# A change to a kernel

A Trainium2 kernel in raw Bass. Each change is traced through the code before it is run; then its result is given, and at the end why.

## The inputs

From the reference program:

~~~python
kernel_name = 'mk_perceiver_d1_seqx_r4_e4efa0'
~~~

The reference program's inputs, by name, type and shape:

~~~text
x: float32 [8, 64, 256]
ctx_1024: float32 [8, 1024, 256]
L0_xattn_Wq: float32 [256, 1024]
L0_xattn_Wkv: float32 [256, 2048]
L0_xattn_Wo: float32 [1024, 256]
L0_xattn_ln1_w: float32 [256]
L0_xattn_ln1_b: float32 [256]
L0_xattn_ln2_w: float32 [256]
L0_xattn_ln2_b: float32 [256]
L0_attn_norm_w: float32 [256]
L0_attn_norm_b: float32 [256]
L0_attn_W_in: float32 [256, 1024]
L0_attn_conv_w: float32 [512, 4]
L0_attn_conv_b: float32 [512]
L0_attn_x_proj_w: float32 [512, 33]
L0_attn_dt_w: float32 [512]
L0_attn_dt_b: float32 [512]
L0_attn_A_log: float32 [512, 16]
L0_attn_D: float32 [512]
L0_attn_W_out: float32 [512, 256]
L0_ffn_combine_weights: float32 [2048, 8]
L0_ffn_top_idx: int32 [512, 8]
L0_ffn_W1: float32 [8, 256, 1024]
L0_ffn_b1: float32 [8, 1024]
L0_ffn_W2: float32 [8, 1024, 256]
L0_ffn_b2: float32 [8, 256]
~~~

## The kernel

This version passes the check below. Parts that the changes do not touch are left out, as marked.

~~~python
from contextlib import ExitStack
import concourse.bass as bass
from concourse import mybir
F32 = mybir.dt.float32
F32R = mybir.dt.float32r
BF16 = mybir.dt.bfloat16
I32 = mybir.dt.int32
ALU = mybir.AluOpType
ACT = mybir.ActivationFunctionType
X = mybir.AxisListType.X
ds = bass.ds
P = 128
EPS = 1e-5
def perceiver_kernel(nc, x, ctx_in, Wq, Wkv, Wo, ln1_w, ln1_b, ln2_w, ln2_b,
                     norm_w, norm_b, W_in, conv_w, conv_b, x_proj_w, dt_w, dt_b, A_log, D_skip, W_out,
                     combine_w, top_idx, W1, b1, W2, b2, out):
    B, L, C = x.shape
    S = ctx_in.shape[1]
# ... lines 19 to 21 left out
    CK = C // P
    SJ = S // P
    T = B * L
    TT = T // P
    BP = P // L
    DI = conv_w.shape[0]
    DT = DI // P
    TAPS = conv_w.shape[1]
    NS = A_log.shape[1]
# ... lines 31 to 38 stand in the diff
    assert HP == MISC and C == 2 * P and P == 2 * L and SJ == 8 and TT * P == T == 512
    top = ExitStack()
    with top:
        def sem(name):
            return top.enter_context(nc.semaphore(name))
        def sb(stack, name, shape, dt=F32):
            return stack.enter_context(nc.sbuf_tensor(name, shape, dt))
        def row(v):
            return v.rearrange("(a d) -> a d", a=1)
        ident = sb(top, "ident", [P, P])
        x1 = sb(top, "x1", [P, TT, C])
        q_t = sb(top, "q_t", [P, HP, T])
        psum = top.enter_context(nc.psum_tensor("psum", [P, 8, 512], F32))
# ... lines 52 to 105 left out
        mam = ExitStack()
        room = q_t[:].rearrange("p h t -> p (h t)")
        used = [0]
        def part(*shape):
            size = 1
            for n in shape:
                size *= n
            view = room[:, used[0]:used[0] + size]
            used[0] += size
            return view.rearrange("p (a b) -> p a b", b=shape[-1])
        win = part(CK, 2 * DI)
        wout = part(DT, C)
        wxp = part(DT, NX)
        convw = part(DT, TAPS)
# ... lines 120 to 142 stand in the diff
        trstd = sb(mam, "trstd", [P, TT])
# ... lines 144 to 184 stand in the diff
            "s_id", "s_pstat", "s_pln", "s_platt", "s_pevac", "s_pq", "s_pqe", "s_pwk", "s_pwke", "s_plo"))
        s_cst, s_cmv, s_cvar, s_crs, s_cnm, s_csh, s_cz, s_cw, s_cn, s_khi, s_klo, s_qcur = (sem(n) for n in (
            "s_cst", "s_cmv", "s_cvar", "s_crs", "s_cnm", "s_csh", "s_cz", "s_cw", "s_cn", "s_khi", "s_klo",
            "s_qcur"))
        s_misc, s_mhi, s_mlo = sem("s_misc"), sem("s_mhi"), sem("s_mlo")
        s_latl, s_latm = sem("s_latl"), sem("s_latm")
        (s_lg, s_mx, s_nb, s_exp, s_expl, s_tA, s_tB, s_tC, s_hA, s_hB, s_hC, s_lA, s_lB, s_lC,
         s_den, s_rd, s_pv, s_y, s_yt, s_yte, s_o, s_oe) = (sem(n) for n in (
             "s_lg", "s_mx", "s_nb", "s_exp", "s_expl", "s_tA", "s_tB", "s_tC", "s_hA", "s_hB", "s_hC",
             "s_lA", "s_lB", "s_lC", "s_den", "s_rd", "s_pv", "s_y", "s_yt", "s_yte", "s_o", "s_oe"))
        s_wo, s_woe = sem("s_wo"), sem("s_woe")
        (m_stat, m_ln, m_xt, m_xte, m_xz, m_xze, m_zz, m_conv, m_xc, m_dbc, m_dhi, m_dlo, m_dt0, m_dtu, m_dta,
         m_dtx, m_sel, m_aneg, m_b, m_bs, m_c, m_dec, m_z0, m_drv, m_scan, m_rd, m_acc, m_y, m_out) = (
# ... lines 198 to 206 stand in the diff
            if hp >= n:
                return b, slot, hp - n
            if isinstance(b, int) and b == 0:
                return None
            return b - 1, 1 - slot, hp - n + HP
        def apart(eng):
            eng.sem_inc(s_apart, 1)
        def misc_count(b, m):
            return MISC * b + m + 1
        def misc_dst(slot, m, hi):
# ... lines 217 to 220 left out
            return (kvt_hi if hi else kvt_lo)[slot][:, k, h * 512:(h + 1) * 512]
        def misc_src(m):
            return MB.rearrange("p (a l) -> p a l", l=L) if m < 4 else MB
        def all_steps(loops, body, drain):
            body(0, 0, True, None)
            with loops.Fori(0, B // 2 - 1) as p:
                body(2 * p + 1, 1, True, None)
# ... lines 228 to 233 stand in the diff
            sp.dma_start(x_lat[:], x.rearrange("b l c -> l b c")).then_inc(ld_xlat, 16)
            sp.dma_start(ctx_nat[:], ctx_in[0].rearrange("(p j) c -> p j c", j=SJ)).then_inc(ld_ctx, 16)
            for i, v in enumerate((ln2_w, ln2_b)):
                sp.dma_start(ln2wb[:, i, :], row(v).to_broadcast((L, C))).then_inc(ld_vec2, 16)
            wkv = Wkv.rearrange("(k p) n -> p k n", p=P)
            sp.dma_start(wk_nat[:], wkv[:, :, 0:INNER]).then_inc(ld_wk, 16)
            for i, v in enumerate((ln1_w, ln1_b)):
                sp.dma_start(ln1wb[:, i, :], row(v).to_broadcast((P, C))).then_inc(ld_vec, 16)
            sp.dma_start(wq_sb[:], Wq.rearrange("(k p) n -> p k n", p=P)).then_inc(ld_wq, 16)
            sp.dma_start(wv[:], wkv[:, :, INNER:2 * INNER]).then_inc(ld_wvo, 16)
            sp.dma_start(wo[:], Wo.rearrange("(h p) n -> p h n", p=P)).then_inc(ld_wvo, 16)
            sp.dma_start(x1[:], x.rearrange("(t b) l c -> (b l) t c", b=BP)).then_inc(ld_wvo, 16)
            with sp.Fori(1, B) as b:
                sp.wait_ge(s_misc, MISC * b)
                sp.wait_ge(s_klo, b)
                sp.dma_start(ctx_nat[:], ctx_in[ds(b, 1)].rearrange("a (p j) c -> p (a j) c", j=SJ))\
                    .then_inc(ld_ctx, 16)
            sp.wait_ge(s_qcur, B)
            sp.dma_start(win[:], W_in.rearrange("(k p) n -> p k n", p=P)).then_inc(ld_mam, 16)
            sp.dma_start(wout[:], W_out.rearrange("(k p) n -> p k n", p=P)).then_inc(ld_mam, 16)
            sp.dma_start(wxp[:], x_proj_w.rearrange("(k p) n -> p k n", p=P)).then_inc(ld_mam, 16)
            sp.dma_start(convw[:], conv_w.rearrange("(k p) n -> p k n", p=P)).then_inc(ld_mam, 16)
            with nc.allow_non_contiguous_dma(reason="four short vectors"):
                for i, v in enumerate((conv_b, dt_w, dt_b, D_skip)):
                    sp.dma_start(dvec[:, i, :], v.rearrange("(k p) -> p k", p=P)).then_inc(ld_mam, 16)
# ... lines 259 to 281 stand in the diff
            done = [0]
            def link(ins):
                done[0] += 1
                ins.then_inc(s_pool, 1)
                pool.wait_ge(s_pool, done[0])
            link(pool.memset(ident[:], 0.0))
            pool.affine_select(out=ident[:], in_=ident[:], compare_op=ALU.not_equal, fill=1.0, base=0,
                               pattern=[[-1, P]], channel_multiplier=1).then_inc(s_id, 1)
# ... lines 290 to 300 left out
            def context(b, slot):
# ... lines 302 to 314 left out
                shape = (P, SJ // 2, C)
# ... lines 316 to 331 left out
            pool.tensor_tensor(lat_lo[:], x_lat[:], lat_hi[:].bitcast(F32), ALU.subtract).then_inc(s_plat, 1)
# ... lines 333 to 338 left out
            pool.wait_ge(s_woe, B // 2)
            link(pool.memset(thalf[:], -0.5))
            link(pool.memset(xpad[:], 0.0))
            pool.tensor_scalar(ident_r[:], ident[0:NX, 0:NX], 1.0, 0.0, ALU.mult, ALU.add).then_inc(m_sel, 1)
            pool.wait_ge(m_stat, 1)
            pool.tensor_scalar(tvar[:], tmv[:, :, 1], 1.0, EPS, ALU.mult, ALU.add)
# ... lines 345 to 365 stand in the diff
        @block.vector
        def _(dve):
            done = [0]
            def link(ins):
                done[0] += 1
                ins.then_inc(s_dve, 1)
                dve.wait_ge(s_dve, done[0])
# ... lines 373 to 472 left out
            def drain(b, slot, pair):
                step(b, slot, 0, False, False, pair)
                for hp in (1, 2, 3):
                    p3 = back(b, slot, hp, 3)
                    if p3[0] is not b:
                        dve.wait_ge(s_yt, count(p3[0], p3[2]))
                        dve.tensor_copy(y_t[:], OC[:, 0:C].rearrange("p (k m) -> p k m", k=CK)).then_inc(s_yte, 1)
                    if hp == 3:
                        dve.wait_ge(s_wo, pair + 1)
                        dve.tensor_tensor(x1[:, ds(pair, 1), :], x1[:, ds(pair, 1), :], MB[:, 0:C].unsqueeze(1),
# ... lines 483 to 490 stand in the diff
                    last = dve.tensor_scalar(dst[:, t, :], x1[:, t, :], tmv[:, t, 0:1], rstd[:, t:t + 1],
                                             ALU.subtract, ALU.mult)
            link(last)
            dve.wait_ge(ld_mam, 16 * 11)
            link(dve.tensor_tensor(xn[:], xn[:], nwb[:, 0:1, :].to_broadcast((P, TT, C)), ALU.mult))
            dve.tensor_tensor(xn[:], xn[:], nwb[:, 1:2, :].to_broadcast((P, TT, C)), ALU.add).then_inc(m_ln, 1)
            dve.wait_ge(m_xt, 1)
            link(dve.tensor_copy(xn_t[:], LG))
            dve.sem_inc(m_xte, 1)
            for d in range(DT):
                dve.wait_ge(m_xze, d + 1)
                o = conv[:, d, :].rearrange("p (b l) -> p b l", l=L)
                link(dve.tensor_scalar(o, xpad[:, d, :, 0:L], convw[:, d, 0:1], dvec[:, 0, d:d + 1],
                                       ALU.mult, ALU.add))
                for k in range(1, TAPS):
                    ins = dve.scalar_tensor_tensor(out=o, in0=xpad[:, d, :, k:k + L], scalar=convw[:, d, k:k + 1],
                                                   in1=o, op0=ALU.mult, op1=ALU.add)
# ... lines 508 to 519 stand in the diff
            dve.tensor_tensor(dtx[:], dts[:], xc[:], ALU.mult).then_inc(m_dtx, 1)
            for n in range(NS):
                i = n % 2
                dve.wait_ge(m_z0, n + 1)
                dve.wait_ge(m_drv, n + 1)
                flat = "p a b -> p (a b)"
                dve.tensor_tensor_scan(state[i][:].rearrange(flat), dec[i][:].rearrange(flat),
                                       drive[i][:].rearrange(flat), 0.0, ALU.mult, ALU.add).then_inc(m_scan, 1)
                dve.wait_ge(m_scan, n + 1)
# ... lines 529 to 533 left out
            dve.wait_ge(m_acc, NS)
# ... lines 535 to 537 left out
            dve.tensor_tensor(conv[:], conv[:], zs[:], ALU.mult).then_inc(m_y, 1)
            for t in range(TT):
                dve.wait_ge(m_y, 2 + t)
                link(dve.tensor_tensor(mres[:, t, :], mres[:, t, :], psum[:, 4 + t, 0:C], ALU.add))
                dve.tensor_tensor(x1[:, t, :], x1[:, t, :], mres[:, t, :], ALU.add).then_inc(m_out, 1)
            dve.wait_ge(m_out, TT)
            stats(x1, fstat, fmv, TT).then_inc(f_stat, 1)
            dve.wait_ge(f_rs, 1)
# ... lines 546 to 587 stand in the diff
                act.wait_ge(s_pwk, g + 1)
                act.activation(wk_t[:, 2 * g:2 * g + 2, :], TP[g % 2].rearrange("p (a c) -> p a c", c=C), ACT.Copy)\
                    .then_inc(s_pwke, 1)
            act.wait_ge(s_pevac, 1)
            act.activation(latt_hi[:], LG, ACT.Copy).then_inc(s_pevac, 1)
            for t in range(HP):
                act.wait_ge(s_pq, t + 1)
                act.activation(q_t[:, t, :], psum[:, 4 + t % 2, :], ACT.Copy).then_inc(s_pqe, 1)
            act.wait_ge(s_pqe, HP)
            act.activation(q_cur[:], q_t[:, :, 0:L], ACT.Copy).then_inc(s_qcur, 1)
# ... lines 598 to 602 left out
            def tail_hi(part, now):
                b, slot, hp = now
                u = hp % 2
                turned, high, where, t0, t1 = {"A": (s_tA, s_hA, TP[0], 0, 4), "B": (s_tB, s_hB, TP[1], 4, 8),
# ... lines 607 to 612 left out
            def mean_value(now):
# ... lines 614 to 616 left out
                before = back(b, slot, hp, 1)
# ... lines 618 to 626 left out
            def step(b, slot, hp, live, more, pair):
# ... lines 628 to 635 left out
                if live:
                    act.wait_ge(s_nb, count(b, hp))
                    act.activation(prob[:], LG.rearrange("p a n -> p (a n)"), ACT.Exp,
                                   bias=nbias[slot][:, hp:hp + 1], scale=SCALE,
# ... lines 640 to 642 left out
                    act.activation(prob_lat[hp % 2][:], LAT[:, hp * L:(hp + 1) * L], ACT.Exp,
                                   bias=nbias[slot][:, hp:hp + 1], scale=SCALE,
# ... lines 645 to 661 left out
            act.wait_ge(ld_mam, 16 * 11)
            act.activation(a_neg[:], a_neg[:], ACT.Exp).then_inc(m_aneg, 1)
            act.wait_ge(m_aneg, 1)
            act.activation(a_neg[:], a_neg[:], ACT.Copy, scale=-1.0).then_inc(m_aneg, 1)
            act.wait_ge(m_ln, 1)
            for t in range(2 * DT):
                act.wait_ge(m_xz, t + 1)
                if t < DT:
                    act.activation(xpad[:, t, :, TAPS - 1:], psum[:, t % 2, :].rearrange("p (b l) -> p b l", l=L),
# ... lines 671 to 676 stand in the diff
            act.wait_ge(m_dbc, 1)
            act.activation(dbc_hi[:], psum[0:NX, 2, :], ACT.Copy).then_inc(m_dhi, 1)
            for d in range(DT):
                act.wait_ge(m_dtu, d + 1)
                act.activation(read[0][:, d, :], state[0][:, d, :], ACT.Abs).then_inc(s_act, 1)
            for d in range(DT):
                act.wait_ge(s_act, d + 1)
                act.activation(read[0][:, d, :], read[0][:, d, :], ACT.Exp, scale=-1.0).then_inc(s_act, 1)
            for d in range(DT):
                act.wait_ge(s_act, DT + d + 1)
                act.activation(read[1][:, d, :], read[0][:, d, :], ACT.Ln, bias=1.0).then_inc(m_dta, 1)
            act.wait_ge(m_dtx, 1)
            for n in range(NS):
# ... lines 690 to 693 left out
                act.activation(bmat[i][:], psum[:, 4 + 3 * i, :], ACT.Copy).then_inc(m_bs, 1)
                if n >= 2:
                    act.wait_ge(m_scan, n - 1)
# ... lines 697 to 710 stand in the diff
            pe.wait_ge(ld_wk, 16)
            for g in range(HP // 2):
                if g >= 2:
                    pe.wait_ge(s_pwke, g - 1)
                for a in range(2):
                    for k in range(CK):
                        last = pe.transpose(TP[g % 2][:, (2 * a + k) * P:(2 * a + k + 1) * P],
                                            wk_nat[:, k, (2 * g + a) * P:(2 * g + a + 1) * P], ident[:])
# ... lines 719 to 778 left out
            def turn(now, part):
# ... lines 780 to 786 left out
                before = back(b, slot, hp, 1)
# ... lines 788 to 794 left out
            def times_rows(now):
# ... lines 796 to 799 left out
                before = back(b, slot, hp, 1)
# ... lines 801 to 811 left out
            def turn_value(now):
                b, slot, hp = now
                pe.wait_ge(s_y, count(b, hp))
                before = back(b, slot, hp, 1)
# ... lines 816 to 876 left out
            for k in range(CK):
                for t in range(TT):
                    last = pe.transpose(psum[:, k, t * P:(t + 1) * P], xn[:, t, k * P:(k + 1) * P], ident[:])
            last.then_inc(m_xt, 1)
            pe.wait_ge(m_xte, 1)
            for t in range(2 * DT):
                if t >= 2:
                    pe.wait_ge(m_xze, t - 1)
                for k in range(CK):
# ... lines 886 to 895 stand in the diff
                same = ident_r[:, r:r + 1].to_broadcast((NX, P))
                pe.matmul(where, same, dbc_hi[:], start=True, stop=False)
                return pe.matmul(where, same, dbc_lo[:], start=False, stop=True)
            spread(psum[:, 3, :], 0).then_inc(m_dt0, 1)
            pe.wait_ge(m_xze, 2 * DT)
            pe.wait_ge(m_dtx, 1)
            def spread_in(n):
                if n >= 2:
                    pe.wait_ge(m_bs, n - 1)
                spread(psum[:, 4 + 3 * (n % 2), :], 1 + n).then_inc(m_b, 1)
            def spread_out(n):
# ... lines 907 to 912 stand in the diff
            for n in range(NS):
                if n + 2 < NS:
                    spread_in(n + 2)
                pe.wait_ge(m_rd, n + 1)
                for d in range(DT):
                    last = pe.matmul(psum[:, d, :], ident[:], read[n % 2][:, d, :], start=(n == 0),
                                     stop=(n == NS - 1))
# ... lines 920 to 979 stand in the diff
        'L0_attn_W_out', 'L0_ffn_combine_weights', 'L0_ffn_top_idx', 'L0_ffn_W1', 'L0_ffn_b1', 'L0_ffn_W2',
        'L0_ffn_b2']
_OUTS = [((8, 64, 256), 'float32')]
def kernel(**inputs):
# ... lines 984 to 989 left out
    for name in _INS:
        a = _np.ascontiguousarray(inputs[name])
        arrays[f"in_{name}_dram"] = a
        args.append(nc.dram_tensor(f"in_{name}_dram", a.shape, _mybir.dt.from_np(a.dtype), kind="ExternalInput").ap())
    for i, (shape, dtype) in enumerate(_OUTS):
        dt = _mybir.dt.from_np(_np.dtype(dtype))
        args.append(nc.dram_tensor(f"out_{i}_dram", shape, dt, kind="ExternalOutput").ap())
# ... lines 997 to 1000 left out
~~~

## The check

Each version is built for the chip and then run in the instruction-level simulator with its race detector on. The run must end, and the outputs must be finite and agree with the reference within bounds. A version can fail by a data race, a semaphore race, a deadlock, NaN or inf, wrong values, a read of memory that it has not written, or a refusal by the build. The simulator fills memory that was never written with NaN and refuses most reads of bytes that still belong to an earlier tile. The race detector takes semaphore waits and drains, with what follows from them, as order. Queue order serves between TensorE's matmuls and transposes, except in the row-tile case below; on another engine it does not order a compute instruction's write after an earlier compute instruction's read, whatever the distance. It also counts as data races, when nothing orders them, two engines on one PSUM bank and 32-partition quadrant, reads included; two matmuls from different row tiles of one tiling mode into one bank and quadrant; and two Pool instructions in which different Q7 cores both read or both write the same 16 partitions, the cores being counted from each operand's start partition. A wait on an engine's compute instruction covers its earlier compute instructions. Most reads of SBUF or PSUM bytes last written under another tensor's name are refused, padding included.

## Change 1, to the kernel above

~~~diff
--- before.py
+++ after.py
@@ -31,8 +31,10 @@
     NX = x_proj_w.shape[1]
     E, _, FF = W1.shape
     FT = FF // P
-    SLOTS = top_idx.shape[0]
-    SC = SLOTS // P
+    SC = top_idx.shape[0] // P
+    RING = 4
+    EG = E // RING
+    ROUNDS = T // P
     SCALE = float(DH) ** -0.5
     GT = 4
     MISC = 8
@@ -120,23 +122,32 @@
         dvec = part(4, DT)
         a_neg = part(DT, NS)
         nwb = part(2, C)
+        idx_rows = part(3, SC * E)
+        pick = sb(mam, "pick", [P, TT, E, P], F32R)
+        w1, w2 = [sb(mam, "w1_0", [P, CK, FF])], [sb(mam, "w2_0", [P, FT, C])]
+        onehot = sb(mam, "onehot", [P, SC * E, P], BF16)
+        onetile = sb(mam, "onetile", [P, SC * E, TT], BF16)
+        place_f = sb(mam, "place_f", [P, SC * E])
+        tile_f = sb(mam, "tile_f", [P, SC * E])
+        iota_i = sb(mam, "iota_i", [P, P], I32)
+        iota_f = sb(mam, "iota_f", [P, P])
+        before = sb(mam, "before", [P, P], BF16)
+        ones = sb(mam, "ones", [P, P], BF16)
+        valid = sb(mam, "valid", [P, TT, E], BF16)
+        slot_of = sb(mam, "slot_of", [P, TT, E])
+        most = sb(mam, "most", [P, 1])
+        most_i = sb(mam, "most_i", [P, 1], I32)
+        comb = sb(mam, "comb", [P, TT, E])
+        coef = sb(mam, "coef", [P, TT, E])
+        coef_hl = sb(mam, "coef_hl", [P, TT, E, 2], F32R)
+        b1_rows = sb(mam, "b1_rows", [E * FT, P])
+        b1_t = sb(mam, "b1_t", [P, E * FT])
         mres = sb(mam, "mres", [P, TT, C])
-        xn = sb(mam, "xn", [P, TT, C])
-        xn_t = sb(mam, "xn_t", [P, CK, T])
-        xpad = sb(mam, "xpad", [P, DT, B, L + TAPS - 1])
         conv = sb(mam, "conv", [P, DT, T])
-        xc = sb(mam, "xc", [P, DT, T])
-        zs = sb(mam, "zs", [P, DT, T])
-        dts = sb(mam, "dts", [P, DT, T])
-        dtx = sb(mam, "dtx", [P, DT, T])
         ident_r = sb(mam, "ident_r", [NX, NX], F32R)
         dbc_hi = sb(mam, "dbc_hi", [NX, T], F32R)
         dbc_lo = sb(mam, "dbc_lo", [NX, T], F32R)
         bmat = [sb(mam, f"bmat{i}", [P, T]) for i in range(2)]
-        dec = [sb(mam, f"dec{i}", [P, DT, T]) for i in range(2)]
-        drive = [sb(mam, f"drive{i}", [P, DT, T]) for i in range(2)]
-        state = [sb(mam, f"state{i}", [P, DT, T]) for i in range(2)]
-        read = [sb(mam, f"read{i}", [P, DT, T]) for i in range(2)]
         tstat = sb(mam, "tstat", [P, TT, 6])
         tmv = sb(mam, "tmv", [P, TT, 2])
         tvar = sb(mam, "tvar", [P, TT])
@@ -144,41 +155,58 @@
         tvar2 = sb(mam, "tvar2", [P, TT])
         trstd2 = sb(mam, "trstd2", [P, TT])
         thalf = sb(mam, "thalf", [P, TT])
+        front = ExitStack()
+        xn = sb(front, "xn", [P, TT, C])
+        xn_t = sb(front, "xn_t", [P, CK, T])
+        xpad = sb(front, "xpad", [P, DT, B, L + TAPS - 1])
+        front.close()
+        w1.append(sb(mam, "w1_1", [P, CK, FF]))
+        w2.append(sb(mam, "w2_1", [P, FT, C]))
+        sb(mam, "rest_of_front", [P, DT * B * (L + TAPS - 1) + TT * C + CK * T - CK * FF - FT * C])
+        steps = ExitStack()
+        dec = [sb(steps, f"dec{i}", [P, DT, T]) for i in range(2)]
+        drive = [sb(steps, f"drive{i}", [P, DT, T]) for i in range(2)]
+        steps.close()
+        for i in (2, 3):
+            w1.append(sb(mam, f"w1_{i}", [P, CK, FF]))
+            w2.append(sb(mam, f"w2_{i}", [P, FT, C]))
+        res = ExitStack()
+        read = [sb(res, f"read{i}", [P, DT, T]) for i in range(2)]
+        state = [sb(res, f"state{i}", [P, DT, T]) for i in range(2)]
+        res.close()
+        pick_t = sb(mam, "pick_t", [P, E, T], F32R)
+        xg_t = sb(mam, "xg_t", [P, CK, E, P])
+        hid = sb(mam, "hid", [P, FT, P])
+        acc_t = sb(mam, "acc_t", [P, CK, T])
+        oper = ExitStack()
+        dts = sb(oper, "dts", [P, DT, T])
+        dtx = sb(oper, "dtx", [P, DT, T])
+        xc = sb(oper, "xc", [P, DT, T])
+        zs = sb(oper, "zs", [P, DT, T])
+        oper.close()
+        coef_t = sb(mam, "coef_t", [E, T])
+        b2_sb = sb(mam, "b2_sb", [E, C])
+        coef_slot = sb(mam, "coef_slot", [P, E])
+        o_s = sb(mam, "o_s", [P, C])
+        o_hi = sb(mam, "o_hi", [P, C], F32R)
+        o_lo = sb(mam, "o_lo", [P, C], F32R)
+        f_nat = sb(mam, "f_nat", [P, TT, C])
+        f_hi = sb(mam, "f_hi", [P, TT, C], F32R)
+        f_lo = sb(mam, "f_lo", [P, TT, C], F32R)
+        res_nat = sb(mam, "res_nat", [P, TT, C])
+        fstat = sb(mam, "fstat", [P, TT, 6])
+        fmv = sb(mam, "fmv", [P, TT, 2])
+        fvar = sb(mam, "fvar", [P, TT])
+        frstd = sb(mam, "frstd", [P, TT])
+        fhalf = sb(mam, "fhalf", [P, TT])
         mam.close()
-        ffn = ExitStack()
-        w1 = [sb(ffn, f"w1_{i}", [P, CK, FF]) for i in range(2)]
-        w2 = [sb(ffn, f"w2_{i}", [P, FT, C]) for i in range(2)]
-        hid = sb(ffn, "hid", [P, FT, T])
-        f_nat = sb(ffn, "f_nat", [P, TT, C])
-        f_t = sb(ffn, "f_t", [P, CK, T])
-        acc = sb(ffn, "acc", [P, TT, C])
-        b1_rows = sb(ffn, "b1_rows", [E * FT, P])
-        b1_t = sb(ffn, "b1_t", [P, E * FT])
-        b2_sb = sb(ffn, "b2_sb", [E, C])
-        idx_i = sb(ffn, "idx_i", [P, SC, E], I32)
-        idx_f = sb(ffn, "idx_f", [P, SC, E])
-        iota_i = sb(ffn, "iota_i", [P, T], I32)
-        iota_f = sb(ffn, "iota_f", [P, T])
-        onehot = [sb(ffn, f"onehot{i}", [P, SC, T], BF16) for i in range(2)]
-        ones = sb(ffn, "ones", [P, 2], BF16)
-        comb = sb(ffn, "comb", [P, TT, E])
-        coef = sb(ffn, "coef", [P, TT, E])
-        coef_t = sb(ffn, "coef_t", [E, T])
-        fstat = sb(ffn, "fstat", [P, TT, 6])
-        fmv = sb(ffn, "fmv", [P, TT, 2])
-        fvar = sb(ffn, "fvar", [P, TT])
-        frstd = sb(ffn, "frstd", [P, TT])
-        fnm = sb(ffn, "fnm", [P, TT])
-        fshift = sb(ffn, "fshift", [P, TT])
-        fhalf = sb(ffn, "fhalf", [P, TT])
-        ffn.close()
         LG, TP, PV, LAT, OC, MB = psum[:, 0:2, :], [psum[:, 2, :], psum[:, 3, :]], psum[:, 4, 0:C], \
             psum[:, 5, :], psum[:, 6, :], psum[:, 7, :]
         ld_xlat, ld_vec, ld_wq, ld_wk, ld_wvo, ld_ctx = (sem(n) for n in (
             "ld_xlat", "ld_vec", "ld_wq", "ld_wk", "ld_wvo", "ld_ctx"))
         ld_vec2 = sem("ld_vec2")
-        ld_mam, ld_ffn, ld_out = sem("ld_mam"), sem("ld_ffn"), sem("ld_out")
-        ld_e = [sem(f"ld_e{i}") for i in range(2)]
+        ld_mam, ld_idx, ld_comb, ld_b2, ld_out = (sem(n) for n in ("ld_mam", "ld_idx", "ld_comb", "ld_b2", "ld_out"))
+        ld_e = [sem(f"ld_e{i}") for i in range(RING)]
         s_dve, s_pool, s_act, s_pe = sem("s_dve"), sem("s_pool"), sem("s_act"), sem("s_pe")
         s_apart, s_psc, s_plat, m_rs, f_rs = (sem(n) for n in ("s_apart", "s_psc", "s_plat", "m_rs", "f_rs"))
         s_id, s_pstat, s_pln, s_platt, s_pevac, s_pq, s_pqe, s_pwk, s_pwke, s_plo = (sem(n) for n in (
@@ -198,9 +226,11 @@
             sem("m_" + n) for n in (
                 "stat ln xt xte xz xze zz conv xc dbc dhi dlo dt0 dtu dta dtx sel aneg b bs c dec z0 drv scan rd "
                 "acc y out").split())
-        (f_stat, f_ln, f_x, f_xe, f_b1, f_cast, f_iota, f_oh, f_cnt, f_coef, f_ct, f_cte, f_b2, f_h, f_he, f_o,
-         f_oe, f_done) = (sem("f_" + n) for n in (
-             "stat ln x xe b1 cast iota oh cnt coef ct cte b2 h he o oe done").split())
+        r_idx, r_tab, r_oh, r_cnt, r_val, r_pre, r_pos, r_b1, r_b1e = (sem("r_" + n) for n in (
+            "idx tab oh cnt val pre pos b1 b1e").split())
+        (f_stat, f_ln, f_hi_done, f_lo_done, f_hl, f_ct, f_cte, f_pick, f_turn, f_turned, f_cs, f_cse, f_gat, f_gate,
+         f_h, f_he, f_o, f_os, f_oh, f_ol, f_sc, f_sce, f_b2, f_shift, f_all, f_fin, f_done) = (sem("f_" + n) for n in (
+             "stat ln hi lo hl ct cte pick turn turned cs cse gat gate h he o os oh ol sc sce b2 shift all fin done").split())
         def count(b, hp):
             return HP * b + hp + 1
         def back(b, slot, hp, n):
@@ -228,6 +258,12 @@
                 body(2 * p + 2, 0, True, p)
             body(B - 1, 1, False, None)
             drain(B, 0, B // 2 - 1)
+        def further_rounds(eng, do_round):
+            eng.wait_ge(r_pos, 2)
+            longest = eng.value_load(most_i[0:1, 0:1], min_val=0, max_val=T)
+            with eng.If(longest > P):
+                with eng.Fori(1, ROUNDS) as r:
+                    do_round(r)
         block = top.enter_context(nc.Block())
         @block.sync
         def _(sp):
@@ -259,23 +295,34 @@
             sp.dma_start(a_neg[:], A_log.rearrange("(k p) n -> p k n", p=P)).then_inc(ld_mam, 16)
             for i, v in enumerate((norm_w, norm_b)):
                 sp.dma_start(nwb[:, i, :], row(v).to_broadcast((P, C))).then_inc(ld_mam, 16)
-            sp.wait_ge(m_out, TT)
-            sp.dma_start(idx_i[:], top_idx.rearrange("(j p) e -> p j e", p=P)).then_inc(ld_ffn, 16)
-            sp.dma_start(comb[:], combine_w[0:T, :].rearrange("(t p) e -> p t e", p=P)).then_inc(ld_ffn, 16)
-            sp.dma_start(b1_rows[:], b1.rearrange("e (f p) -> (e f) p", p=P)).then_inc(ld_ffn, 16)
-            sp.dma_start(b2_sb[:], b2).then_inc(ld_ffn, 16)
+            with nc.allow_non_contiguous_dma(reason="a short table"):
+                sp.dma_start(idx_rows[:, 0, :].bitcast(I32).rearrange("p (j e) -> p j e", e=E),
+                             top_idx.rearrange("(j p) e -> p j e", p=P)).then_inc(ld_idx, 16)
             def load_expert(e, i):
                 sp.dma_start(w1[i][:], W1[ds(e, 1)].rearrange("a (k p) n -> p (a k) n", p=P)).then_inc(ld_e[i], 16)
                 sp.dma_start(w2[i][:], W2[ds(e, 1)].rearrange("a (k p) n -> p (a k) n", p=P)).then_inc(ld_e[i], 16)
+            sp.wait_ge(s_woe, B // 2)
+            sp.dma_start(comb[:], combine_w[0:T, :].rearrange("(t p) e -> p t e", p=P)).then_inc(ld_comb, 16)
+            sp.dma_start(b1_rows[:], b1.rearrange("e (f p) -> (e f) p", p=P)).then_inc(ld_comb, 16)
             load_expert(0, 0)
+            sp.wait_ge(m_conv, DT)
             load_expert(1, 1)
-            with sp.Fori(1, E // 2) as q:
-                for i in range(2):
-                    sp.wait_ge(f_o, TT * (2 * q - 1 + i))
-                    load_expert(2 * q + i, i)
+            sp.wait_ge(m_scan, NS)
+            load_expert(2, 2)
+            load_expert(3, 3)
+            sp.wait_ge(m_y, 1)
+            sp.dma_start(b2_sb[:], b2).then_inc(ld_b2, 16)
+            for e in range(RING, E):
+                sp.wait_ge(f_o, e - RING + 1)
+                load_expert(e, e % RING)
+            def more_loads(r):
+                for e in range(E):
+                    sp.wait_ge(f_o, E * r + e - RING + 1)
+                    load_expert(e, e % RING)
+            further_rounds(sp, more_loads)
             for t in range(TT):
                 sp.wait_ge(f_done, t + 1)
-                sp.dma_start(out.rearrange("(t b) l c -> t (b l) c", b=BP)[t], acc[:, t, :]).then_inc(ld_out, 16)
+                sp.dma_start(out.rearrange("(t b) l c -> t (b l) c", b=BP)[t], res_nat[:, t, :]).then_inc(ld_out, 16)
             sp.wait_ge(ld_out, 16 * TT)
         @block.gpsimd
         def _(pool):
@@ -345,21 +392,28 @@
             link(pool.tensor_scalar(tvar2[:], tmv[:, :, 1], 1.0 + EPS, EPS * EPS, ALU.mult, ALU.add))
             pool.tensor_tensor(trstd[:], tvar[:], thalf[:], ALU.pow)
             pool.tensor_tensor(trstd2[:], tvar2[:], thalf[:], ALU.pow).then_inc(m_rs, 1)
+            link(pool.memset(ones[:], 1.0))
+            link(pool.affine_select(out=before[:], in_=ones[:], compare_op=ALU.is_ge, fill=0.0, base=0,
+                                    pattern=[[1, P]], channel_multiplier=-1))
+            link(pool.iota(iota_i[:], pattern=[[1, P]], base=0, channel_multiplier=0))
+            link(pool.tensor_copy(iota_f[:], iota_i[:]))
+            pool.sem_inc(r_tab, 1)
+            pool.wait_ge(r_pos, 2)
+            link(pool.tensor_scalar(coef_hl[:, :, :, 0], coef[:], 1.0, 0.0, ALU.mult, ALU.add))
+            pool.tensor_tensor(coef_hl[:, :, :, 1], coef[:], coef_hl[:, :, :, 0].bitcast(F32), ALU.subtract)\
+                .then_inc(f_hl, 1)
             for n in range(NS):
                 i = n % 2
-                pool.wait_ge(m_dec, n + 1)
-                pool.memset(dec[i][:].rearrange("p a (b l) -> p (a b) l", l=L)[:, :, 0:1], 0.0).then_inc(m_z0, 1)
                 pool.wait_ge(m_bs, n + 1)
                 pool.wait_ge(m_dtx, 1)
                 if n >= 2:
                     pool.wait_ge(m_scan, n - 1)
                 pool.tensor_tensor(drive[i][:], dtx[:], bmat[i][:].unsqueeze(1).to_broadcast((P, DT, T)),
                                    ALU.mult).then_inc(m_drv, 1)
+                pool.wait_ge(m_dec, n + 1)
+                pool.memset(dec[i][:].rearrange("p a (b l) -> p (a b) l", l=L)[:, :, 0:1], 0.0).then_inc(m_z0, 1)
             pool.wait_ge(m_out, TT)
             link(pool.memset(fhalf[:], -0.5))
-            link(pool.memset(ones[:], 1.0))
-            link(pool.iota(iota_i[:], pattern=[[1, T]], base=0, channel_multiplier=0))
-            pool.sem_inc(f_iota, 1)
             pool.wait_ge(f_stat, 1)
             link(pool.tensor_scalar(fvar[:], fmv[:, :, 1], 1.0, EPS, ALU.mult, ALU.add))
             pool.tensor_tensor(frstd[:], fvar[:], fhalf[:], ALU.pow).then_inc(f_rs, 1)
@@ -483,8 +537,20 @@
                                           ALU.add).then_inc(s_woe, 1)
             dve.wait_ge(ld_wvo, 48)
             all_steps(dve, body, drain)
+            dve.wait_ge(ld_idx, 16)
+            index = idx_rows[:].bitcast(I32)
+            dve.tensor_scalar(index[:, 1, :], index[:, 0, :], P - 1, None, ALU.bitwise_and)
+            link(dve.tensor_scalar(index[:, 2, :], index[:, 0, :], P.bit_length() - 1, None, ALU.arith_shift_right))
             dve.wait_ge(s_woe, B // 2)
+            dve.tensor_copy(place_f[:], index[:, 1, :])
+            dve.tensor_copy(tile_f[:], index[:, 2, :]).then_inc(r_idx, 1)
             stats(x1, tstat, tmv, TT).then_inc(m_stat, 1)
+            dve.wait_ge(r_tab, 1)
+            dve.wait_ge(r_idx, 1)
+            dve.tensor_tensor(onetile[:], iota_f[:, 0:TT].unsqueeze(1).to_broadcast((P, SC * E, TT)),
+                              tile_f[:].unsqueeze(2).to_broadcast((P, SC * E, TT)), ALU.is_equal)
+            dve.tensor_tensor(onehot[:], iota_f[:].unsqueeze(1).to_broadcast((P, SC * E, P)),
+                              place_f[:].unsqueeze(2).to_broadcast((P, SC * E, P)), ALU.is_equal).then_inc(r_oh, 1)
             dve.wait_ge(m_rs, 1)
             for rstd, dst in ((trstd2, xn), (trstd, mres)):
                 for t in range(TT):
@@ -508,12 +574,37 @@
                     if k < TAPS - 1:
                         link(ins)
                 ins.then_inc(m_conv, 1)
+            dve.wait_ge(r_cnt, 1)
+            counts = psum[:, 7, 0:TT * E].rearrange("p (e t) -> p t e", t=TT)
+            dve.tensor_scalar(valid[:], counts, 1.0, None, ALU.min).then_inc(r_val, 1)
+            dve.wait_ge(ld_comb, 32)
+            dve.tensor_tensor(coef[:], counts, comb[:], ALU.mult).then_inc(r_val, 1)
             dve.wait_ge(m_dhi, 1)
             dve.tensor_tensor(dbc_lo[:], psum[0:NX, 2, :], dbc_hi[:].bitcast(F32), ALU.subtract).then_inc(m_dlo, 1)
+            dve.wait_ge(r_pre, 1)
+            link(dve.tensor_tensor(slot_of[:], psum[:, 7, 64:64 + TT * E].rearrange("p (t e) -> p t e", e=E),
+                                   valid[:], ALU.mult))
+            dve.tensor_scalar(slot_of[:], slot_of[:], 1.0, None, ALU.subtract).then_inc(r_pos, 1)
+            link(dve.tensor_reduce(most[:], psum[:, 7, 128:128 + E], X, ALU.max))
+            dve.tensor_copy(most_i[:], most[:]).then_inc(r_pos, 1)
             dve.wait_ge(m_dt0, 1)
             for d in range(DT):
                 dve.tensor_scalar(state[0][:, d, :], psum[:, 3, :], dvec[:, 1, d:d + 1], dvec[:, 2, d:d + 1],
                                   ALU.mult, ALU.add).then_inc(m_dtu, 1)
+            def picks(r):
+                if not isinstance(r, int):
+                    dve.wait_ge(f_cs, r)
+                    dve.wait_ge(f_gat, EG * CK * r)
+                    apart(dve)
+                    dve.tensor_scalar(slot_of[:], slot_of[:], -float(P), None, ALU.add).then_inc(f_shift, 1)
+                    dve.wait_ge(f_shift, r)
+                    apart(dve)
+                dve.tensor_tensor(pick[:].rearrange("p t e s -> p (t e) s"),
+                                  iota_f[:].unsqueeze(1).to_broadcast((P, TT * E, P)),
+                                  slot_of[:].rearrange("p t e -> p (t e)").unsqueeze(2).to_broadcast((P, TT * E, P)),
+                                  ALU.is_equal).then_inc(f_pick, 1)
+            dve.wait_ge(r_pos, 2)
+            picks(0)
             dve.wait_ge(m_dta, DT)
             link(dve.scalar_tensor_tensor(out=dts[:], in0=state[0][:], scalar=0.0, in1=read[1][:],
                                           op0=ALU.max, op1=ALU.add))
@@ -546,42 +637,43 @@
             for t in range(TT):
                 last = dve.tensor_scalar(f_nat[:, t, :], x1[:, t, :], fmv[:, t, 0:1], frstd[:, t:t + 1],
                                          ALU.subtract, ALU.mult)
-            last.then_inc(f_ln, 1)
-            dve.wait_ge(ld_ffn, 64)
-            dve.tensor_copy(idx_f[:], idx_i[:]).then_inc(f_cast, 1)
-            dve.wait_ge(f_iota, 1)
-            dve.tensor_copy(iota_f[:], iota_i[:]).then_inc(f_cast, 1)
-            dve.wait_ge(f_cast, 2)
-            for e in range(E):
-                if e >= 2:
-                    dve.wait_ge(f_cnt, e - 1)
-                for j in range(SC):
-                    last = dve.tensor_scalar(onehot[e % 2][:, j, :], iota_f[:], idx_f[:, j, e:e + 1], None,
-                                             ALU.is_equal)
-                last.then_inc(f_oh, 1)
-            dve.wait_ge(f_cnt, E)
-            dve.tensor_tensor(coef[:], psum[:, 4, 0:TT * E].rearrange("p (e t) -> p t e", t=TT), comb[:], ALU.mult)\
-                .then_inc(f_coef, 1)
-            dve.wait_ge(f_x, 1)
-            dve.tensor_copy(f_t[:], LG).then_inc(f_xe, 1)
-            dve.wait_ge(f_b1, 1)
-            dve.tensor_copy(b1_t[:], psum[:, 5, 0:E * FT]).then_inc(f_xe, 1)
-            dve.wait_ge(f_ct, 1)
-            dve.tensor_copy(coef_t[:], psum[0:E, 6, :]).then_inc(f_cte, 1)
+                last.then_inc(f_ln, 1)
             for t in range(TT):
-                dve.wait_ge(f_b2, t + 1)
-                dve.tensor_tensor(acc[:, t, :], x1[:, t, :], psum[:, 4 + t, 0:C], ALU.add).then_inc(f_oe, 1)
-            with dve.Fori(0, E // 2) as q:
-                for i in range(2):
-                    for t in range(TT):
-                        dve.wait_ge(f_o, TT * (2 * q + i) + t + 1)
-                        dve.wait_ge(f_oe, TT * (2 * q + i + 1) )
-                        dve.scalar_tensor_tensor(out=acc[:, t, :], in0=psum[:, 4 + t, 0:C],
-                                                 scalar=coef[:, t, ds(2 * q + i, 1)], in1=acc[:, t, :],
-                                                 op0=ALU.mult, op1=ALU.add).then_inc(f_oe, 1)
+                dve.wait_ge(f_hi_done, t + 1)
+                dve.tensor_tensor(f_lo[:, t, :], f_nat[:, t, :], f_hi[:, t, :].bitcast(F32), ALU.subtract)\
+                    .then_inc(f_lo_done, 1)
+            for k in range(CK):
+                dve.wait_ge(f_b2, k + 1)
+                dve.tensor_copy(acc_t[:, k, :], psum[:, 6 + k, :]).then_inc(f_sce, 1)
+            def expert_round(r):
+                dve.wait_ge(f_cs, r + 1)
+                apart(dve)
+                dve.tensor_reduce(coef_slot[:], psum[:, 4, 0:2 * E].rearrange("p (e h) -> p e h", h=2), X, ALU.add)\
+                    .then_inc(f_cse, 1)
+                dve.wait_ge(f_cse, r + 1)
+                apart(dve)
+                with dve.Fori(0, EG) as q:
+                    for i in range(RING):
+                        e = E * r + RING * q + i
+                        dve.wait_ge(f_o, e + 1)
+                        dve.tensor_scalar(o_s[:], psum[:, 4 + i % 2, 0:C], coef_slot[:, ds(RING * q + i, 1)], None,
+                                          ALU.mult).then_inc(f_os, 1)
+                        dve.wait_ge(f_oh, e + 1)
+                        dve.tensor_tensor(o_lo[:], o_s[:], o_hi[:].bitcast(F32), ALU.subtract).then_inc(f_ol, 1)
+                    dve.wait_ge(f_sc, EG * r + q + 1)
+                    dve.wait_ge(f_sce, CK * (EG * r + q + 1))
+                    for k in range(CK):
+                        dve.tensor_tensor(acc_t[:, k, :], acc_t[:, k, :], psum[:, 6 + k, :], ALU.add)\
+                            .then_inc(f_sce, 1)
+            expert_round(0)
+            def next_round(r):
+                picks(r)
+                expert_round(r)
+            further_rounds(dve, next_round)
+            dve.sem_inc(f_all, ROUNDS)
             for t in range(TT):
-                dve.wait_ge(f_oe, TT * E + t + 1)
-                dve.sem_inc(f_done, 1)
+                dve.wait_ge(f_fin, t + 1)
+                dve.tensor_tensor(res_nat[:, t, :], x1[:, t, :], psum[:, t, 0:C], ALU.add).then_inc(f_done, 1)
         @block.scalar
         def _(act):
             for g in range(HP // 2):
@@ -671,6 +763,8 @@
                                    ACT.Copy).then_inc(m_xze, 1)
                 else:
                     act.activation(zs[:, t - DT, :], psum[:, t % 2, :], ACT.Silu).then_inc(m_xze, 1)
+            act.wait_ge(r_b1, 1)
+            act.activation(b1_t[:], psum[:, 6, 0:E * FT], ACT.Copy).then_inc(r_b1e, 1)
             for d in range(DT):
                 act.wait_ge(m_conv, d + 1)
                 act.activation(xc[:, d, :], conv[:, d, :], ACT.Silu).then_inc(m_xc, 1)
@@ -697,14 +791,39 @@
                 for d in range(DT):
                     last = act.activation(dec[i][:, d, :], dts[:, d, :], ACT.Exp, scale=a_neg[:, d, n:n + 1])
                 last.then_inc(m_dec, 1)
-            act.wait_ge(f_xe, 2)
-            with act.Fori(0, E // 2) as q:
-                for i in range(2):
-                    e = 2 * q + i
-                    for f in range(FT):
-                        act.wait_ge(f_h, FT * e + f + 1)
-                        act.activation(hid[:, f, :], psum[:, f % 4, :], ACT.Gelu_apprx_tanh,
-                                       bias=b1_t[:, ds(FT * e + f, 1)]).then_inc(f_he, 1)
+            def turned(r, half):
+                for e in range(half * RING, (half + 1) * RING):
+                    act.wait_ge(f_turn, E * r + e + 1)
+                    act.activation(pick_t[:, e, :], psum[:, 4 + e % RING, :], ACT.Copy).then_inc(f_turned, 1)
+            def expert_round(r):
+                for g in range(EG):
+                    for k in range(CK):
+                        act.wait_ge(f_gat, CK * EG * r + CK * g + k + 1)
+                        act.activation(xg_t[:, k, g * RING:(g + 1) * RING, :],
+                                       psum[:, CK * g + k, :].rearrange("p (e s) -> p e s", s=P), ACT.Copy)\
+                            .then_inc(f_gate, 1)
+                with act.Fori(0, EG) as q:
+                    for i in range(RING):
+                        e = E * r + RING * q + i
+                        for f in range(FT):
+                            act.wait_ge(f_h, FT * e + f + 1)
+                            act.activation(hid[:, f, :], psum[:, f % 4, 0:P], ACT.Gelu_apprx_tanh,
+                                           bias=b1_t[:, ds(FT * (RING * q + i) + f, 1)]).then_inc(f_he, 1)
+                        act.wait_ge(f_os, e + 1)
+                        act.activation(o_hi[:], o_s[:], ACT.Copy).then_inc(f_oh, 1)
+            turned(0, 0)
+            turned(0, 1)
+            act.wait_ge(f_ct, 1)
+            act.activation(coef_t[:], psum[0:E, 5, :], ACT.Copy).then_inc(f_cte, 1)
+            for t in range(TT):
+                act.wait_ge(f_ln, t + 1)
+                act.activation(f_hi[:, t, :], f_nat[:, t, :], ACT.Copy).then_inc(f_hi_done, 1)
+            expert_round(0)
+            def next_round(r):
+                turned(r, 0)
+                turned(r, 1)
+                expert_round(r)
+            further_rounds(act, next_round)
         @block.tensor
         def _(pe):
             pe.wait_ge(s_id, 1)
@@ -886,10 +1005,28 @@
                     last = pe.matmul(psum[:, t % 2, :], win[:, k, t * P:(t + 1) * P], xn_t[:, k, :],
                                      start=(k == 0), stop=(k == CK - 1))
                 last.then_inc(m_xz, 1)
+            pe.wait_ge(ld_comb, 32)
+            pe.transpose(psum[:, 6, 0:E * FT], b1_rows[:], ident[0:E * FT, 0:E * FT]).then_inc(r_b1, 1)
+            pe.wait_ge(r_oh, 1)
+            for e in range(E):
+                for j in range(SC):
+                    last = pe.matmul(psum[:, 7, e * TT:(e + 1) * TT], onehot[:, j * E + e, :],
+                                     onetile[:, j * E + e, :], start=(j == 0), stop=(j == SC - 1))
+            last.then_inc(r_cnt, 1)
             for d in range(DT):
                 pe.wait_ge(m_xc, d + 1)
                 last = pe.matmul(psum[0:NX, 2, :], wxp[:, d, :], xc[:, d, :], start=(d == 0), stop=(d == DT - 1))
             last.then_inc(m_dbc, 1)
+            pe.wait_ge(r_val, 2)
+            upto = psum[:, 7, 64:64 + TT * E].rearrange("p (t e) -> p t e", e=E)
+            pe.matmul(upto, before[:], valid[:], start=True, stop=False)
+            for t in range(TT - 1):
+                pe.matmul(upto[:, t + 1:, :], ones[:], valid[:, t:t + 1, :].to_broadcast((P, TT - 1 - t, E)),
+                          start=False, stop=(t == TT - 2))
+            for t in range(TT):
+                last = pe.matmul(psum[:, 7, 128:128 + E], ones[:], valid[:, t, :], start=(t == 0),
+                                 stop=(t == TT - 1))
+            last.then_inc(r_pre, 1)
             pe.wait_ge(m_dlo, 1)
             pe.wait_ge(m_sel, 1)
             def spread(where, r):
@@ -907,6 +1044,8 @@
                 if n >= 2:
                     pe.wait_ge(m_rd, n - 1)
                 spread(psum[:, 5 + n % 2, :], 1 + NS + n).then_inc(m_c, 1)
+            pe.wait_ge(r_pos, 2)
+            pe.wait_ge(r_b1e, 1)
             for n in range(2):
                 spread_in(n)
                 spread_out(n)
@@ -920,60 +1059,103 @@
                 last.then_inc(m_acc, 1)
                 if n + 2 < NS:
                     spread_out(n + 2)
+            def turn_picks(r, half):
+                for e in range(half * RING, (half + 1) * RING):
+                    if half == 1:
+                        pe.wait_ge(f_turned, E * r + e - RING + 1)
+                    for t in range(TT):
+                        last = pe.transpose(psum[:, 4 + e % RING, t * P:(t + 1) * P], pick[:, t, e, :].bitcast(F32),
+                                            ident[:])
+                    last.then_inc(f_turn, 1)
+            pe.wait_ge(f_pick, 1)
+            pe.wait_ge(m_bs, NS)
+            pe.wait_ge(m_rd, NS)
+            turn_picks(0, 0)
             pe.wait_ge(m_y, 1)
             for t in range(TT):
+                pe.wait_ge(f_turned, t + 1)
                 for d in range(DT):
                     last = pe.matmul(psum[:, 4 + t, 0:C], conv[:, d, t * P:(t + 1) * P], wout[:, d, :],
                                      start=(d == 0), stop=(d == DT - 1))
                 last.then_inc(m_y, 1)
+            def slot_weights(r):
+                pe.wait_ge(f_hl, 1)
+                pe.wait_ge(f_turned, E * r + RING + 1)
+                for e in range(E):
+                    for t in range(TT):
+                        last = pe.matmul(psum[:, 4, 2 * e:2 * e + 2], pick[:, t, e, :], coef_hl[:, t, e, :],
+                                         start=(t == 0), stop=(t == TT - 1))
+                last.then_inc(f_cs, 1)
+            def expert_round(r):
+                for g in range(EG):
+                    for k in range(CK):
+                        for t in range(TT):
+                            for part in (f_hi, f_lo):
+                                last = pe.matmul(psum[:, CK * g + k, :], part[:, t, k * P:(k + 1) * P],
+                                                 pick[:, t, g * RING:(g + 1) * RING, :].rearrange("p e s -> p (e s)"),
+                                                 start=(t == 0 and part is f_hi), stop=(t == TT - 1 and part is f_lo))
+                        last.then_inc(f_gat, 1)
+                pe.wait_ge(f_gate, CK * EG * (r + 1))
+                def to_tokens(q, i):
+                    pe.wait_ge(f_ol, E * r + RING * q + i + 1)
+                    if i == 0:
+                        pe.wait_ge(f_sce, CK * (EG * r + q + 1))
+                    for k in range(CK):
+                        for part in (o_hi, o_lo):
+                            last = pe.matmul(psum[:, 6 + k, :], part[:, k * P:(k + 1) * P],
+                                             pick_t[:, ds(RING * q + i, 1), :].rearrange("p e t -> p (e t)"),
+                                             start=(i == 0 and part is o_hi), stop=(i == RING - 1 and part is o_lo))
+                    return last
+                apart(pe)
+                with pe.Fori(0, EG) as q:
+                    for i in range(RING):
+                        e = E * r + RING * q + i
+                        pe.wait_ge(ld_e[i], 32 * (EG * r + q + 1))
+                        for f in range(FT):
+                            if f >= 4:
+                                pe.wait_ge(f_he, FT * e + f - 3)
+                            for k in range(CK):
+                                last = pe.matmul(psum[:, f % 4, 0:P], w1[i][:, k, f * P:(f + 1) * P],
+                                                 xg_t[:, k, ds(RING * q + i, 1), :].rearrange("p e s -> p (e s)"),
+                                                 start=(k == 0), stop=(k == CK - 1))
+                            last.then_inc(f_h, 1)
+                        if i > 0:
+                            to_tokens(q, i - 1)
+                        pe.wait_ge(f_he, FT * (e + 1))
+                        if i == 0:
+                            pe.wait_ge(f_cse, r + 1)
+                        for f in range(FT):
+                            last = pe.matmul(psum[:, 4 + i % 2, 0:C], hid[:, f, :], w2[i][:, f, :],
+                                             start=(f == 0), stop=(f == FT - 1))
+                        last.then_inc(f_o, 1)
+                    to_tokens(q, RING - 1).then_inc(f_sc, 1)
             pe.wait_ge(m_out, TT)
-            pe.wait_ge(f_iota, 1)
-            for e in range(E):
-                pe.wait_ge(f_oh, e + 1)
-                for t in range(TT):
-                    for j in range(SC):
-                        last = pe.matmul(psum[:, 4, e * TT + t:e * TT + t + 1],
-                                         onehot[e % 2][:, j, t * P:(t + 1) * P], ones[:, 0:1],
-                                         start=(j == 0), stop=(j == SC - 1))
-                last.then_inc(f_cnt, 1)
-            pe.wait_ge(f_ln, 1)
-            for k in range(CK):
-                for t in range(TT):
-                    last = pe.transpose(psum[:, k, t * P:(t + 1) * P], f_nat[:, t, k * P:(k + 1) * P], ident[:])
-            last.then_inc(f_x, 1)
-            pe.wait_ge(ld_ffn, 64)
-            pe.transpose(psum[:, 5, 0:E * FT], b1_rows[:], ident[0:E * FT, 0:E * FT]).then_inc(f_b1, 1)
-            pe.wait_ge(f_coef, 1)
+            turn_picks(0, 1)
+            slot_weights(0)
+            pe.wait_ge(f_turned, E)
             for t in range(TT):
-                last = pe.transpose(psum[0:E, 6, t * P:(t + 1) * P], coef[:, t, :], ident[:])
+                last = pe.transpose(psum[0:E, 5, t * P:(t + 1) * P], coef[:, t, :], ident[:])
             last.then_inc(f_ct, 1)
             pe.wait_ge(f_cte, 1)
-            pe.wait_ge(f_xe, 2)
+            pe.wait_ge(ld_b2, 16)
+            for k in range(CK):
+                pe.matmul(psum[:, 6 + k, :], b2_sb[:, k * P:(k + 1) * P], coef_t[:], start=True, stop=True)\
+                    .then_inc(f_b2, 1)
+            pe.wait_ge(f_lo_done, TT)
+            expert_round(0)
+            def next_round(r):
+                pe.wait_ge(f_pick, r + 1)
+                pe.wait_ge(f_sce, CK * (EG * r + 1))
+                turn_picks(r, 0)
+                turn_picks(r, 1)
+                slot_weights(r)
+                expert_round(r)
+            further_rounds(pe, next_round)
+            pe.wait_ge(f_all, ROUNDS)
             for t in range(TT):
-                pe.matmul(psum[:, 4 + t, 0:C], coef_t[:, t * P:(t + 1) * P], b2_sb[:], start=True, stop=True)\
-                    .then_inc(f_b2, 1)
-            with pe.Fori(0, E // 2) as q:
-                for i in range(2):
-                    e = 2 * q + i
-                    pe.wait_ge(ld_e[i], 32 * (q + 1))
-                    for f in range(FT):
-                        if f >= 4:
-                            pe.wait_ge(f_he, FT * e + f - 3)
-                        elif i == 1:
-                            pe.wait_ge(f_he, FT * e)
-                        else:
-                            pe.wait_ge(f_he, FT * e)
-                        for k in range(CK):
-                            last = pe.matmul(psum[:, f % 4, :], w1[i][:, k, f * P:(f + 1) * P], f_t[:, k, :],
-                                             start=(k == 0), stop=(k == CK - 1))
-                        last.then_inc(f_h, 1)
-                    pe.wait_ge(f_he, FT * e + FT)
-                    for t in range(TT):
-                        pe.wait_ge(f_oe, TT * e + t + 1)
-                        for f in range(FT):
-                            last = pe.matmul(psum[:, 4 + t, 0:C], hid[:, f, t * P:(t + 1) * P], w2[i][:, f, :],
-                                             start=(f == 0), stop=(f == FT - 1))
-                        last.then_inc(f_o, 1)
+                for k in range(CK):
+                    last = pe.transpose(psum[:, t, k * P:(k + 1) * P], acc_t[:, k, t * P:(t + 1) * P], ident[:])
+                last.then_inc(f_fin, 1)
 _INS = ['x', 'ctx_1024', 'L0_xattn_Wq', 'L0_xattn_Wkv', 'L0_xattn_Wo', 'L0_xattn_ln1_w', 'L0_xattn_ln1_b',
         'L0_xattn_ln2_w', 'L0_xattn_ln2_b', 'L0_attn_norm_w', 'L0_attn_norm_b', 'L0_attn_W_in', 'L0_attn_conv_w',
         'L0_attn_conv_b', 'L0_attn_x_proj_w', 'L0_attn_dt_w', 'L0_attn_dt_b', 'L0_attn_A_log', 'L0_attn_D',
~~~

### Trace

1. Hunks in order.
- Constants: `SC`, `RING`, `EG`, `ROUNDS`.
- Allocations: `idx_rows` joins the `q_t` room. Routing tables are added. The stacks `front`, `steps`, `res` and `oper` are closed early, and expert buffers are placed over them.
- Semaphores: `ld_idx`, `ld_comb`, `ld_b2`, four `ld_e`, and the `r_*` and `f_*` sets.
- `further_rounds`: a runtime `If` on `most_i`.
- SP: early expert loads gated by `s_woe`, `m_conv`, `m_scan`, `m_y`.
- Pool: `before`, `ones`, iota, `coef_hl`; the drive multiply moves ahead of the dec memset.
- DVE: index split, one-hots, counts, slots, `picks`, `expert_round`, final add.
- ACT: `b1_t`, `turned`, gather copies, Gelu, `o_hi`.
- PE: bank 6 bias transpose, bank 7 counts and prefix, `turn_picks`, gather, experts, final transposes.

2. Sizes. The asserts give CK=2, TT=4, T=512, P=128, L=64, so B=8. The output shape (8, 64, 256) agrees. `rest_of_front` has `DT * B * (L + TAPS - 1) + TT * C + CK * T - CK * FF - FT * C` floats. CK*FF + FT*C is 4*FF. With DT=4 and TAPS=4 the front is 2144 + 1024 + 1024 = 4192 floats, so FF=1024 leaves 96. Whatever FF is, `w1_1` begins where `xn` began, because `front.close()` comes just before it. `xn` spans floats 0 to 1023 of that region and `xn_t` 1024 to 2047. `w1_1` and `w2_1` together span 4*FF floats from 0, so they cover `xn_t` whenever FF is at least 512. The branch `if f >= 4` in the FT loop points to FT above 4, so FF is at least 640 and `xn_t` is covered.

3. Room in `q_t`: HP*T = 8*512 = 4096 floats. With DT=4, `win` takes 2048, `wout` 1024 and `nwb` 512, which leaves 512 for `wxp`, the short tables and `idx_rows` of 24*SC with E=8. The load of `idx_rows` follows `sp.wait_ge(s_qcur, B)`, like the other loads into that room. Its bytes carry the name `q_t`, as do its reads. Nothing fails here.

4. `load_expert(0, 0)` writes `w1_0` and `w2_0`, in `mam`, after `sp.wait_ge(s_woe, B // 2)`. What lies under them is declared in lines left out. Pool's memset of `xpad` used the same gate. Nothing printed shows a conflict.

5. `load_expert(1, 1)` follows `sp.wait_ge(m_conv, DT)`. Who still reads the front region at that moment? `xn` is read by DVE and by the PE transposes that end in `m_xt`. DVE waits for `m_xt` before it writes `xn_t`, so those reads are covered. `xpad` is read by the convolutions, whose last instruction for each d carries `m_conv`, so it is covered too.

6. `xn_t` remains. Its readers are the PE matmuls `pe.matmul(psum[:, t % 2, :], win[:, k, t * P:(t + 1) * P], xn_t[:, k, :], ...)` for t in range(2*DT), that is t = 0 to 7 with DT=4. ACT evacuates t = 0 to 3 into `xpad` and t = 4 to 7 into `zs`, each with one increment of `m_xze`. The convolution for d waits `dve.wait_ge(m_xze, d + 1)`.
- First trip, d=0: `m_xze` at 1 covers PE t=0.
- Middle, d=2: `m_xze` at 3 covers t=0 to 2.
- Last, d=3: `m_xze` at 4 covers ACT's first four evacuations, hence PE up to t=3.
So `m_conv` = 4 implies only t = 0 to 3. PE t=4 needs `m_xze` 3, t=5 needs 4, t=6 needs 5 and t=7 needs 6. None of those waits holds SP back.

7. Does anything else order t = 4 to 7 before the load? SP's earlier waits are `s_woe` and `s_qcur`, both of which precede `m_ln`. DVE, between `m_xte` and the last `m_conv`, waits only on `m_xze` up to DT and on its own links. Pool is not in that chain. ACT increments `m_xze` for `zs` after the xpad evacuations, and SP never waits on that semaphore. Completion order on PE does not help either: the last PE instruction covered is t=3, and the later ones come after it. The DMA write of `w1_1`/`w2_1` is therefore unordered against the PE reads of `xn_t` for t = 4 to 7. With FF=1024 the second half of the partition bytes of `w1_1` (k=1) is exactly `xn_t`.

8. Is it only formal? By the Trainium skill's VectorE page a two-input fp32 operation of 512 elements takes about 0.7 µs, so sixteen convolution operations take some 11 µs. PE may have finished, but no semaphore says so, and the race detector counts semaphore waits and drains. Before the change `xn_t` was separate from any expert buffer, since the expert loads waited for `m_out`. The printed SP gate does not close this.

9. Other overlays. `w1_2`, `w1_3` and their `w2` lie over `dec` and `drive`, and `m_scan` at NS covers their last reader. `pick_t` lies over `read`: the first `turned` follows `f_turn`, behind PE's last accumulate. `b2_sb` lies over `dts`; the `dtx` product and all `dec` activations precede `m_y`. These close.

10. PSUM. Bank 6 receives the bias transpose, and PE waits `r_b1e` before `spread_out` for n=1 writes it. Bank 7: PE's prefix matmuls wait `r_val` 2, after DVE's reads of the counts, and `spread_in(1)` waits `r_pos` 2. The prefix group starts with a full 32-column start over 64:96; the later start at 128 clears bits, but the earlier group is finished. These close.

11. Deadlock check. Pool waits `r_pos` 2 before its drive work. DVE reaches `r_pos` through `r_cnt`, `r_val`, `m_dhi` and `r_pre`, none of which needs drive. ACT gives `r_b1e` after `r_b1`, which needs only `ld_comb`. No cycle appears. The ring waits `f_o >= e - RING + 1` give e=4 at 1 and e=7 at 4, which is consistent.

12. Forecast: the accesses of steps 6 and 7 are unordered on every schedule, and they come before the expert phase. A data race between the load of `w1_1` and PE's reads of `xn_t` is the expected first failure. The remaining doubt is whether a left-out line adds an order, but the printed chain is contiguous.

Verdict before the run: it fails with a data race (chance of passing: 12 in 100).

### Result

The version failed with a data race.

~~~text
RaceCondition: Single-core race (core 0)
WRITE(w1_1) without proper synchronization with prior op READ(xn_t) which is PE instruction #4327, but this WRITE is only synchronized with PE instructions through #4320. The current op is SDMA packets on HWDGE queue of SP (qSPDynamicHW) engines 0,1,2,3,4,5,6,7,8,9,10,11,12,13,14,15 (#34 on engine 0).
Prior Instruction I-6191 :  PE Matmult wait:S[m_xze]>=6 out=[dt.float32@psum_set+512:[[4096, 128], [1, 512]]] in=[dt.float32@xn_t_set:[[1024, 128], [1, 512]], dt.float32@q_t_set+896:[[4096, 128], [1, 128]]] start_tensor_calc=True stop_tensor_calc=False tile_size=(128, 128) tile_position=(0, 0) 
Current Instruction I-98 :  SP DMACopy wait:S[m_conv]>=4 out=[dt.float32@w1_1_set:[[2048, 128], [1024, 2], [1, 1024]]] in=[dt.float32@in_L0_ffn_W1_dram_set+262144:[[1024, 128], [131072, 2], [1, 1024]]] queue=qSPDynamicHW mode=Copy oob_is_err=True cce_op=AluOpType.bypass single_packet=False ant_dge_precooked=True  update:S[ld_e1]+=16
~~~

## Trying a fix

Steps 6 and 7 found it: #4327 is t=7, k=0 (`win` offset 896), while `m_conv` 4 covers PE only through #4320, t=3. SP must count all eight `m_xz`. Similarly, `f_all` is raised without waiting for DVE's final `acc_t` adds; a closing `f_sce` wait supplies that.

~~~diff
--- before.py
+++ after.py
@@ -306,4 +306,5 @@
             sp.dma_start(b1_rows[:], b1.rearrange("e (f p) -> (e f) p", p=P)).then_inc(ld_comb, 16)
             load_expert(0, 0)
+            sp.wait_ge(m_xz, 2 * DT)
             sp.wait_ge(m_conv, DT)
             load_expert(1, 1)
@@ -666,4 +667,6 @@
                         dve.tensor_tensor(acc_t[:, k, :], acc_t[:, k, :], psum[:, 6 + k, :], ALU.add)\
                             .then_inc(f_sce, 1)
+                dve.wait_ge(f_sce, CK * (EG * (r + 1) + 1))
+                apart(dve)
             expert_round(0)
             def next_round(r):
~~~

`m_xz` reaches 2 * DT after the last `xn_t` matmul and depends on no later SP load, so the race closes without a deadlock; `m_conv` still guards `xpad`. After round r, `f_sce` stands at CK for the bias plus CK * EG per round, exactly the new wait, on both sides of the `If`. The remaining risk is a fault in the expert phase that the early stop hid. Chance of passing: 77 in 100.

The patched version passed the check.

The patch cures the race: `load_expert(1, 1)` now follows all eight groups that read `xn_t`, and the early load stays. It gives up the load's overlap with groups 4 to 7. The pass also confirms the rest of the run within the check; the patched version was not run on a chip. The `f_sce` wait was not tested alone, and no message named `f_all`, so that hunk is not proven necessary.

## Why change 1 failed

The deciding rule, from the message, is that a write needs synchronization that covers another engine's earlier reads of its bytes. In the passing kernel `ffn` reopened the space freed by `mam.close()`, but `sp.wait_ge(m_out, TT)` stood before every expert load. The Trainium skill's overview calls unsynchronised access to the same memory a real hazard, so a chip could compute `zs` from weights; not run.

The trace in hindsight. Steps 6 and 7 decided it, with the right cause; the run of the patched version agrees.

Step 8 is false in "`xn_t` was separate from any expert buffer": in the old layout, counted in floats from the base of `mam`, `mres` and `xn` take 0 to 2047 and `xn_t` 2048 to 3071. The old `w1_1` took 2048 to 4095 once `mam` closed, so only the `m_out` wait protected it.

Step 7 is false in "SP's earlier waits are `s_woe` and `s_qcur`": `s_misc` and `s_klo` are waited on too, though in the earlier attention phase.

Step 11 is false in "`r_b1`, which needs only `ld_comb`": PE's transpose also stands behind the `m_xze` waits of the preceding loop. No cycle follows from that.

Step 2 guessed DT=4 and FF=1024; the message confirms both. Step 4 rested on left-out lines. No step examined how `f_all` is raised after the last `acc_t` adds.

To carry over. When a load moves forward into bytes freed by an early `close()`, list every reader and writer of each old tensor and check that the waits, with what follows from them, cover all of them; here `m_conv` reached only the first half of the matmul groups reading `xn_t`.
